# Relative-position bias on attention scores, followed by low-rank cross-head mixing

A Trainium2 kernel in raw Bass, and a series of changes to it. Each change is traced through the code, then its result is given.

The scores `x` (16 heads, 1024 by 1024) pass in nine regions of 8 or 15 eight-row tiles through three rotating homes in the SBUF tensor `homes`. GpSimd multiplies a log table by row scales into the `hidden` ring, the scalar engine applies the relu, the PE multiplies by `w2_blocks` into the PSUM tensor `bias`, and the vector engine adds that bias to x, the scalar engine a constant one in partitions 64 to 127 of the first 64 tiles. The PE then mixes heads per column with `mats_b` and per row with `mats_a` into the PSUM tensor `main`; column sums are copied to the home two places on, row sums are added there by `finish_tile`, and the scalar and sync queues store the result. The sync engine loads x pieces and matrix chunks. Hand-written semaphores order everything, among them `x_in`, `y_ready`, `unit_ready`, `main_ready`, `main_taken` and `out_done`.

## The inputs

The reference program's inputs, by name, type and shape:

~~~text
x: float32 [1, 16, 1024, 1024]
L0_conv_W1: float32 [1, 32]
L0_conv_b1: float32 [32]
L0_conv_W2: float32 [32, 16]
L0_conv_b2: float32 [16]
L0_conv_c: float32 []
L0_conv_L_multiplier: float32 []
L0_conv_init_L: float32 []
L1_conv_qw1: float32 [1, 1024, 1, 2, 16]
L1_conv_qw2: float32 [1, 1024, 1, 2, 16]
L1_conv_kw1: float32 [1, 1024, 1, 2, 16]
L1_conv_kw2: float32 [1, 1024, 1, 2, 16]
L1_conv_qdd: float32 [1, 1024, 1, 16]
L1_conv_kdd: float32 [1, 1024, 1, 16]
L1_conv_w: float32 [1, 16, 16]
~~~

## The kernel

This version passes the check below.

~~~python
import concourse.bass as bass
from concourse import mybir
F32 = mybir.dt.float32
ALU = mybir.AluOpType
ACT = mybir.ActivationFunctionType
P = 128
H = 16
S = 1024
W = 128
BLOCKS = S // W
GS = 2
GROUPS = BLOCKS // GS
GP = H * GS
HID = 32
SLOTS = P // HID
ROWS = 8
COLS = ROWS * W
COL_TILES = W // ROWS
BANK = 512
REGION_TILES = (8,) + (15,) * 8
REGIONS = len(REGION_TILES)
FIRST_TILE = [sum(REGION_TILES[:k]) for k in range(REGIONS)]
ALL_TILES = S // ROWS
HALF_TILES = ALL_TILES // 2
HOME_TILES = max(REGION_TILES)
HOMES = 3
STORE_PIECES = {8: (2, 3, 3), 15: (2, 3, 3, 3, 4)}
LOAD_PIECES = {8: (1, 3, 4), 15: (1, 3, 3, 3, 4, 1)}
PAIRS = 4
OPEN_PAIRS = 4
MIXING_PAIRS = 2
PORTIONS = (3, 3, 2)
LAST_PORTIONS = (2, 2)
CHUNK = 32
CHUNK_TILES = CHUNK // ROWS
CHUNKS = S // CHUNK
A_RING = 2
UNIT = 16
UNIT_TILES = UNIT // ROWS
UNITS = S // UNIT
A_UNIT = H * GS * UNIT
RING = 3
SETUP_TILES = 4
TURN_AT = 4
PART = S // 2
TABLE = S + W - 1
DMA = 16
BLOCK_ORDER = (0, 4, 1, 5, 2, 6, 3, 7)
PER_PIECE = BLOCKS * DMA
EPS = 1e-6
SMALL_SCRATCH = 256
def build(nc, x, W1, b1, W2, b2, c, L_mult, init_L, qw1, qw2, kw1, kw2, qdd, kdd, w, out):
    a_mats = nc.dram_tensor("a_mats", (CHUNKS, H, H, CHUNK), F32, kind="Internal").ap()
    b_mats = nc.dram_tensor("b_mats", (BLOCKS, H, H, W), F32, kind="Internal").ap()
    late_scales = nc.dram_tensor("late_scales", (P, PART), F32, kind="Internal").ap()
    from contextlib import ExitStack
    with ExitStack() as ctx:
        def sb(name, shape):
            return ctx.enter_context(nc.sbuf_tensor(name, shape, F32))
        def sem(name):
            return ctx.enter_context(nc.semaphore(name))
        homes = sb("homes", [P, HOMES * HOME_TILES * COLS])
        mats_b = sb("mats_b", [P, GS * H * W])
        mats_in = sb("mats_in", [P, A_RING * H * CHUNK])
        mats_a = sb("mats_a", [P, 2 * A_UNIT])
        own_block = sb("own_block", [P, GS])
        hidden = sb("hidden", [P, RING, COLS])
        log_table = sb("log_table", [P, TABLE])
        row_scale = sb("row_scale", [P, PART])
        w2_blocks = sb("w2_blocks", [P, 2, P // 2])
        w1_col = sb("w1_col", [P, 1])
        b1_col = sb("b1_col", [P, 1])
        b2_col = sb("b2_col", [P, 2])
        relu_b1 = sb("relu_b1", [P, 1])
        zero_col = sb("zero_col", [P, 1])
        slot_col = sb("slot_col", [P, 1])
        c_col = sb("c_col", [P, 1])
        thr_col = sb("thr_col", [P, 3])
        spare_0 = homes[:, (REGION_TILES[0] + 1) * COLS:HOME_TILES * COLS]
        spare_2 = homes[:, (2 * HOME_TILES + REGION_TILES[0]) * COLS:HOMES * HOME_TILES * COLS]
        comp = {"a": spare_2[:, 0:2048], "b": spare_2[:, 2048:4096]}
        term = {"a": spare_0[:, 0:2048], "b": spare_2[:, 4096:6144]}
        turned = term
        first = {"a": spare_2[:, 6144:6400], "b": spare_2[:, 6400:6656]}
        second = {"a": spare_2[:, 6656:6912], "b": spare_2[:, 6912:7168]}
        diag = {"a": spare_0[:, 2048:2176], "b": spare_0[:, 2176:2304]}
        w_eye = spare_0[:, 2304:2560]
        ident = spare_0[:, 2560:2688]
        w2_rows = spare_0[:, 2688:2704]
        scale_late = spare_0[:, 2816:2816 + PART]
        main = ctx.enter_context(nc.psum_tensor("main", [P, 2, COLS], F32))
        bias = ctx.enter_context(nc.psum_tensor("bias", [P, 2, COLS], F32))
        weights_in = {"a": sem("weights_in_a"), "b": sem("weights_in_b")}
        consts_in = sem("consts_in")
        w2_in = sem("w2_in")
        w1_in = sem("w1_in")
        b2_in = sem("b2_in")
        zeroed = sem("zeroed")
        mats_zeroed = sem("mats_zeroed")
        own_made = sem("own_made")
        indices_made = sem("indices_made")
        ident_made = sem("ident_made")
        dve_step = sem("dve_step")
        w2_placed = sem("w2_placed")
        logs_wanted = sem("logs_wanted")
        logs_made = sem("logs_made")
        tables_made = sem("tables_made")
        comp_made = sem("comp_made")
        scales_out = sem("scales_out")
        scales_in = sem("scales_in")
        mats_out = {"a": sem("mats_out_a"), "b": sem("mats_out_b")}
        relu_b1_made = sem("relu_b1_made")
        table_loaded = sem("table_loaded")
        const_bias_made = sem("const_bias_made")
        const_bias_read = sem("const_bias_read")
        x_in = [sem(f"x_in{q}") for q in range(PAIRS)]
        a_in = [sem(f"a_in{i}") for i in range(A_RING)]
        unit_ready = sem("unit_ready")
        b_in = sem("b_in")
        nd_ready = sem("nd_ready")
        hidden_ready = sem("hidden_ready")
        hidden_used = sem("hidden_used")
        y_ready = sem("y_ready")
        y_const_ready = sem("y_const_ready")
        main_ready = sem("main_ready")
        main_taken = [sem(f"main_taken{i}") for i in range(2)]
        out_done = [sem(f"out_done{i}") for i in range(5)]
        def tile_of(k, T):
            return FIRST_TILE[k] + T
        def groups_of(u):
            return 1 if u < HALF_TILES else 2
        def hidden_index(u, g):
            return u + max(0, u - HALF_TILES) + g
        def hidden_tile(u, g):
            return hidden[:, hidden_index(u, g) % RING, :]
        def turned_tile(part, half):
            return half if part == "b" else 2 + TURN_AT + half
        def b_tile(k, C):
            if k == 0:
                return 2 + C + (2 if C >= TURN_AT else 0)
            return SETUP_TILES + FIRST_TILE[k] + COL_TILES * k + C
        def a_tile(k, T):
            return SETUP_TILES + FIRST_TILE[k] + COL_TILES * (k + 1) + T
        def a_tile_of(u):
            k = max(r for r in range(REGIONS) if FIRST_TILE[r] <= u)
            return a_tile(k, u - FIRST_TILE[k])
        def emptied(i):
            return main_taken[i % 2], i // 2 + 1
        def bias_step(k, T):
            return 1 + T * (COL_TILES + REGION_TILES[k] - 3) // (REGION_TILES[k + 1] - 1)
        def bias_tile_at(k, s):
            if k + 1 < REGIONS:
                for T in range(REGION_TILES[k + 1]):
                    if bias_step(k, T) == s:
                        return T
            return None
        def place_of_row(u):
            k = max(r for r in range(REGIONS) if FIRST_TILE[r] <= u)
            return k, COL_TILES + u - FIRST_TILE[k]
        def place_of_bias(u):
            k = max(r for r in range(REGIONS) if FIRST_TILE[r] <= u)
            return (k - 1, bias_step(k - 1, u - FIRST_TILE[k])) if k else (-1, u)
        def place_of_unit(w):
            return place_of_row((w - 1) * UNIT_TILES - 1) if w >= 2 else (0, COL_TILES - 4)
        def chunk_behind(u):
            if u == 0:
                return A_RING
            v, odd = divmod(u + 2 * CHUNK_TILES + 1, CHUNK_TILES)
            return v if odd == 0 and A_RING < v < CHUNKS else None
        def steps(k):
            return range(COL_TILES + REGION_TILES[k])
        def piece_start(sizes, i):
            return sum(sizes[:i])
        def times(pieces, i, k):
            return sum(i < len(pieces[REGION_TILES[r]]) for r in range(k + 1))
        def store_pieces(k):
            return STORE_PIECES[REGION_TILES[k]]
        def load_pieces(k):
            return LOAD_PIECES[REGION_TILES[k]]
        def piece_of(sizes, T):
            return min(i for i in range(len(sizes)) if T < sum(sizes[:i + 1]))
        LOAD_ORDER = [(0, 0), (0, 1), (0, 2)] + [(1, i) for i in range(6)]
        for k in range(2, REGIONS):
            LOAD_ORDER += [(k, i) for i in range(6)]
        def wait_for_x(eng, k, T):
            i = piece_of(load_pieces(k), T)
            if T == piece_start(load_pieces(k), i):
                for landed in x_in:
                    eng.wait_ge(landed, (LOAD_ORDER.index((k, i)) + 1) * GS * DMA)
        low_half, high_half, whole = slice(0, P // 2), slice(P // 2, P), slice(0, P)
        def y_slot(k, T):
            return k % HOMES * HOME_TILES + T
        def x_slot(k, T):
            return (y_slot(k, T) + 1) % (HOMES * HOME_TILES)
        def mixed_slot(k, T):
            return (k + 2) % HOMES * HOME_TILES + T
        def y_rows(into, k, T, b):
            at = homes[into, y_slot(k, T) * COLS:y_slot(k, T) * COLS + COLS]
            return at.rearrange("p (j s b) -> p b j s", s=W, b=2)[:, b]
        def x_rows(of, k, T, b):
            at = homes[of, x_slot(k, T) * COLS:x_slot(k, T) * COLS + COLS]
            return at.rearrange("p (j b s) -> p b j s", s=W, b=2)[:, b]
        def mixed_columns(k, C):
            at = homes[:, mixed_slot(k, 0) * COLS:mixed_slot(k, REGION_TILES[k]) * COLS]
            return at.rearrange("p (t s) -> p t s", s=W)[:, :, C * ROWS:(C + 1) * ROWS]
        def column_sums(k, C):
            half = main[:, b_tile(k, C) % 2, :].rearrange("p (s t) -> p t s", s=ROWS)
            return half[:, 0:REGION_TILES[k] * ROWS, :]
        def of_block(tensor, pitch, b, offset, dims):
            start = (b // GS) * GP + b % GS
            return bass.AP(tensor, start * pitch + offset, [[GS * pitch, H]] + dims)
        def home_rows(b, slot, n):
            return of_block(homes, HOMES * HOME_TILES * COLS, b, slot * COLS, [[W, n], [1, W]])
        def store_block(eng, k, i, b):
            T, n = piece_start(store_pieces(k), i), store_pieces(k)[i] * ROWS
            t0 = tile_of(k, T) * ROWS
            return eng.dma_start(out[0, :, t0:t0 + n, b * W:(b + 1) * W], home_rows(b, mixed_slot(k, T), n))
        def is_last(k, i):
            return i == len(store_pieces(k)) - 1
        def portions_of(k, i):
            return LAST_PORTIONS if is_last(k, i) else PORTIONS
        def portion_blocks(k, i, p):
            sizes = portions_of(k, i)
            return BLOCK_ORDER[sum(sizes[:p]):sum(sizes[:p + 1])]
        def portions_at(k, s):
            found = []
            for r, step in ((k - 1, s + REGION_TILES[k - 1] if k else -1), (k, s - COL_TILES)):
                if r < 0:
                    continue
                for i in range(len(store_pieces(r))):
                    p = step - piece_start(store_pieces(r), i + 1)
                    if 0 <= p < len(portions_of(r, i)):
                        found.append((r, i, p))
            return found
        def rank_one(eng, part, i, dst):
            shape = [P, BLOCKS, H, H]
            u = first[part].rearrange("p (b i m) -> p b i m", b=BLOCKS, i=2)[:, :, i, :]
            v = second[part].rearrange("p (b i m) -> p b i m", b=BLOCKS, i=2)[:, :, i, :]
            return eng.tensor_tensor(dst.rearrange("p (b m n) -> p b m n", b=BLOCKS, m=H),
                                     u.unsqueeze(3).to_broadcast(shape), v.unsqueeze(2).to_broadcast(shape), ALU.mult)
        def diagonal(ap, blocks):
            return bass.AP(ap.tensor, ap.offset, [list(ap.ap[0]), [H * H, blocks], [H + 1, H]])
        block = ctx.enter_context(nc.Block())
        @block.sync
        def _(sp):
            def load_compact(part, v1, v2, vd):
                for dst, src in ((first[part], v1), (second[part], v2)):
                    sp.dma_start(dst.rearrange("p (b i) -> p b i", b=BLOCKS),
                                 src.rearrange("o (b p) g i m -> p (o b) (g i m)", p=P)).then_inc(weights_in[part], DMA)
                sp.dma_start(diag[part].rearrange("p (b m) -> p b m", b=BLOCKS),
                             vd.rearrange("o (b p) g m -> p (o b) (g m)", p=P)).then_inc(weights_in[part], DMA)
            def load_x(k, i):
                T, n = piece_start(load_pieces(k), i), load_pieces(k)[i]
                if k >= 1 and T + 1 >= HOME_TILES:
                    sp.wait_ge(out_done[0], times(STORE_PIECES, 0, k - 1) * PER_PIECE)
                elif k >= 2 and T + 1 < REGION_TILES[k - 2]:
                    left = piece_of(store_pieces(k - 2), min(T + n, REGION_TILES[k - 2] - 1))
                    sp.wait_ge(out_done[left], times(STORE_PIECES, left, k - 2) * PER_PIECE)
                t0 = tile_of(k, T) * ROWS
                for q in range(PAIRS):
                    earlier = LOAD_ORDER.index((k, i)) * PAIRS + q - (OPEN_PAIRS if k < 2 else MIXING_PAIRS)
                    if earlier >= 0:
                        sp.wait_ge(x_in[earlier % PAIRS], (earlier // PAIRS + 1) * GS * DMA)
                    for b in BLOCK_ORDER[q * GS:(q + 1) * GS]:
                        sp.dma_start(home_rows(b, x_slot(k, T), n * ROWS),
                                     x[0, :, t0:t0 + n * ROWS, b * W:(b + 1) * W]).then_inc(x_in[q], DMA)
            def load_mats_a(v):
                if v >= A_RING:
                    sp.wait_ge(unit_ready, (v - A_RING + 1) * (CHUNK // UNIT))
                for g in range(GROUPS):
                    src = bass.AP(a_mats.tensor, v * H * H * CHUNK, [[H * CHUNK, H], [0, GS], [1, H * CHUNK]])
                    sp.dma_start(mats_in[GP * g:GP * (g + 1), v % A_RING * H * CHUNK:(v % A_RING + 1) * H * CHUNK], src)\
                        .then_inc(a_in[v % A_RING], DMA)
            def load_mats_b():
                for b in range(BLOCKS):
                    sp.dma_start(of_block(mats_b, GS * H * W, b, b % GS * W, [[GS * W, H], [1, W]]),
                                 b_mats[b]).then_inc(b_in, DMA)
            def save_mats(part):
                for half in range(2):
                    taken, count = emptied(turned_tile(part, half))
                    sp.wait_ge(taken, count)
                    src = turned[part][:, half * COLS:(half + 1) * COLS]
                    m = slice(half * (H // 2), (half + 1) * (H // 2))
                    if part == "b":
                        dst = b_mats[:, m].rearrange("b m n j -> (m n) b j")
                        src = src.rearrange("p (b j) -> p b j", b=BLOCKS)
                    else:
                        dst = a_mats[:, m].rearrange("v m n e -> (m n) v e")
                        src = src.rearrange("p (v e) -> p v e", e=CHUNK)
                    sp.dma_start(dst, src).then_inc(mats_out[part], DMA)
            load_compact("b", kw1, kw2, kdd)
            load_x(0, 0)
            load_compact("a", qw1, qw2, qdd)
            sp.dma_start(w_eye, w.rearrange("g m n -> g (m n)").partition_broadcast(P)).then_inc(weights_in["a"], DMA)
            load_x(0, 1)
            load_x(0, 2)
            save_mats("b")
            sp.wait_ge(mats_out["b"], 2 * DMA)
            sp.wait_ge(mats_zeroed, 1)
            load_mats_b()
            for i in range(3):
                load_x(1, i)
            save_mats("a")
            load_x(1, 3)
            sp.wait_ge(mats_out["a"], 2 * DMA)
            for v in range(A_RING):
                load_mats_a(v)
            load_x(1, 4)
            sp.wait_ge(tables_made, 3)
            sp.dma_start(late_scales, scale_late).then_inc(scales_out, DMA)
            loaded = [3, 5] + [0] * (REGIONS - 2)
            for k in range(REGIONS):
                while k + 1 < REGIONS and loaded[k + 1] < 5:
                    load_x(k + 1, loaded[k + 1])
                    loaded[k + 1] += 1
                if k == 2:
                    sp.wait_ge(scales_out, DMA)
                    sp.wait_ge(nd_ready, PART // 2 // ROWS)
                    sp.dma_start(row_scale[:, 0:PART // 2], late_scales[:, 0:PART // 2]).then_inc(scales_in, DMA)
                if k == 4:
                    sp.wait_ge(nd_ready, PART // ROWS)
                    sp.dma_start(row_scale[:, PART // 2:], late_scales[:, PART // 2:]).then_inc(scales_in, DMA)
                for T in range(REGION_TILES[k]):
                    v = chunk_behind(tile_of(k, T))
                    if v is not None:
                        load_mats_a(v)
                    if k + 1 < REGIONS and T == min(6, REGION_TILES[k] - 4):
                        load_x(k + 1, 5)
                    if k + 2 < REGIONS and T in (7, 10, 13):
                        load_x(k + 2, loaded[k + 2])
                        loaded[k + 2] += 1
                last = len(store_pieces(k)) - 1
                taken, count = emptied(a_tile(k, REGION_TILES[k] - 1))
                sp.wait_ge(taken, count)
                for b in BLOCK_ORDER[sum(LAST_PORTIONS):]:
                    store_block(sp, k, last, b).then_inc(out_done[last], DMA)
            for i in range(5):
                sp.wait_ge(out_done[i], times(STORE_PIECES, i, REGIONS - 1) * PER_PIECE)
        @block.gpsimd
        def _(pool):
            nc.gpsimd.iota(log_table[:], pattern=[[1, TABLE]], base=-(W - 1), channel_multiplier=0,
                           allow_small_or_imprecise_dtypes=True).then_inc(indices_made, 1)
            pool.wait_ge(indices_made, 1)
            for q in range(SLOTS):
                nc.gpsimd.iota(slot_col[HID * q:HID * (q + 1), :], pattern=[[1, 1]], base=W * q,
                               channel_multiplier=0, allow_small_or_imprecise_dtypes=True).then_inc(indices_made, 1)
            pool.wait_ge(indices_made, SLOTS + 1)
            nc.gpsimd.memset(ident, 0.0).then_inc(ident_made, 1)
            pool.wait_ge(ident_made, 1)
            nc.gpsimd.affine_select(out=ident, in_=ident, compare_op=ALU.not_equal, fill=1.0, base=0,
                                    pattern=[[-1, P]], channel_multiplier=1).then_inc(ident_made, 1)
            pool.wait_ge(ident_made, 2)
            pool.wait_ge(tables_made, 1)
            pool.wait_ge(logs_made, 2)
            pool.wait_ge(own_made, 1)
            tile_of_hidden = [u for u in range(ALL_TILES) for g in range(groups_of(u))]
            spread = 0
            def spread_unit(w):
                v, half = divmod(w, CHUNK // UNIT)
                pool.wait_ge(a_in[v % A_RING], (v // A_RING + 1) * GROUPS * DMA)
                if w >= 2:
                    pool.wait_ge(main_ready, a_tile_of((w - 1) * UNIT_TILES - 1) + 1)
                rows = mats_in[:, v % A_RING * H * CHUNK:(v % A_RING + 1) * H * CHUNK]\
                    .rearrange("p (n e) -> p n e", n=H)[:, :, half * UNIT:(half + 1) * UNIT]
                nc.gpsimd.tensor_tensor(
                    mats_a[:, w % 2 * A_UNIT:(w % 2 + 1) * A_UNIT].rearrange("p (n b e) -> p n b e", n=H, b=GS),
                    rows.unsqueeze(2).to_broadcast([P, H, GS, UNIT]),
                    bass.AP(own_block, 0, [[GS, P], [0, H], [1, GS], [0, UNIT]]), ALU.mult).then_inc(unit_ready, 1)
            for u in range(ALL_TILES):
                t0 = u * ROWS
                if t0 == W:
                    pool.wait_ge(tables_made, 2)
                if t0 == PART:
                    pool.wait_ge(scales_in, DMA)
                if t0 == PART + PART // 2:
                    pool.wait_ge(scales_in, 2 * DMA)
                for g in range(groups_of(u)):
                    h = hidden_index(u, g)
                    while h >= RING and spread < UNITS and place_of_unit(spread) <= place_of_bias(tile_of_hidden[h - RING]):
                        spread_unit(spread)
                        spread += 1
                    if h >= RING:
                        pool.wait_ge(hidden_used, h - RING + 1)
                    logs = log_table[:, t0 - SLOTS * W * g:t0 - SLOTS * W * g + ROWS]
                    scales = row_scale[:, t0 % PART:t0 % PART + ROWS]
                    nc.gpsimd.tensor_tensor(
                        hidden_tile(u, g).rearrange("p (j s) -> p j s", j=ROWS),
                        bass.AP(logs.tensor, logs.offset, [list(logs.ap[0]), [1, ROWS], [1, W]]),
                        bass.AP(scales.tensor, scales.offset, [list(scales.ap[0]), [1, ROWS], [0, W]]),
                        ALU.mult).then_inc(nd_ready, 1)
            while spread < UNITS:
                spread_unit(spread)
                spread += 1
        @block.scalar
        def _(act):
            act.dma_start(c_col[:], c.partition_broadcast(P)).then_inc(consts_in, DMA)
            act.dma_start(thr_col[:, 0:1], L_mult.partition_broadcast(P)).then_inc(consts_in, DMA)
            act.dma_start(thr_col[:, 1:2], init_L.partition_broadcast(P)).then_inc(consts_in, DMA)
            for col, vector in ((w1_col, W1), (b1_col, b1)):
                act.dma_start(col[:, 0:1], bass.AP(vector.tensor, vector.offset, [[0, SLOTS], [1, HID], [1, 1]]))\
                    .then_inc(w1_in, DMA)
            act.dma_start(w2_rows[:], bass.AP(W2.tensor, W2.offset, [[0, SLOTS], [H, HID], [1, H]])).then_inc(w2_in, DMA)
            for g in range(GROUPS):
                act.dma_start(b2_col[GP * g:GP * (g + 1), 0:1],
                              bass.AP(b2.tensor, b2.offset, [[1, H], [0, GS], [1, 1]])).then_inc(b2_in, DMA)
            act.wait_ge(zeroed, 1)
            nc.scalar.activation(relu_b1[:], zero_col[:], ACT.Ln, bias=1.0).then_inc(table_loaded, 1)
            act.wait_ge(logs_wanted, 1)
            nc.scalar.activation(row_scale[:, 0:W], row_scale[:, 0:W], ACT.Ln, bias=1.0, scale=c_col[:, 0:1])\
                .then_inc(logs_made, 1)
            act.wait_ge(logs_wanted, 2)
            nc.scalar.activation(log_table[:], log_table[:], ACT.Ln, bias=1.0, scale=c_col[:, 0:1]).then_inc(logs_made, 1)
            for part in (row_scale[:, W:], scale_late):
                nc.scalar.activation(part, part, ACT.Ln, bias=1.0, scale=c_col[:, 0:1]).then_inc(logs_made, 1)
            act.wait_ge(w1_in, 2 * DMA)
            act.wait_ge(table_loaded, 1)
            nc.scalar.activation(relu_b1[:], b1_col[:], ACT.Relu).then_inc(relu_b1_made, 1)
            nc.scalar.activation(mats_b[:], zero_col[:].to_broadcast([P, GS * H * W]), ACT.Copy)\
                .then_inc(mats_zeroed, 1)
            def make_hidden(u):
                for g in range(groups_of(u)):
                    act.wait_ge(nd_ready, hidden_index(u, g) + 1)
                    nc.scalar.activation(hidden_tile(u, g), hidden_tile(u, g), ACT.Relu, bias=b1_col[:, 0:1])\
                        .then_inc(hidden_ready, 1)
            def add_const_bias(k, T):
                if groups_of(tile_of(k, T)) == 2:
                    return
                wait_for_x(act, k, T)
                if tile_of(k, T):
                    act.wait_ge(y_const_ready, tile_of(k, T))
                for b in range(2):
                    add = nc.scalar.activation(y_rows(high_half, k, T, b), x_rows(high_half, k, T, b),
                                               ACT.Identity, bias=b2_col[high_half, 1:2])
                add.then_inc(y_const_ready, 1)
            def take_turned(part):
                for half in range(2):
                    i = turned_tile(part, half)
                    act.wait_ge(main_ready, i + 1)
                    nc.scalar.activation(turned[part][:, half * COLS:(half + 1) * COLS], main[:, i % 2, :], ACT.Copy)\
                        .then_inc(main_taken[i % 2], 1)
            def take_b(k, C):
                if k == 1 and C == 0:
                    act.wait_ge(mats_out["a"], 2 * DMA)
                    act.wait_ge(scales_out, DMA)
                act.wait_ge(main_ready, b_tile(k, C) + 1)
                nc.scalar.activation(mixed_columns(k, C), column_sums(k, C), ACT.Copy)\
                    .then_inc(main_taken[b_tile(k, C) % 2], 1)
            for T in range(REGION_TILES[0]):
                make_hidden(tile_of(0, T))
                if T == 0:
                    act.wait_ge(const_bias_read, 1)
                add_const_bias(0, T)
                if T == 2:
                    take_turned("b")
            for k in range(REGIONS):
                if k + 1 < REGIONS:
                    make_hidden(tile_of(k + 1, 0))
                for s in steps(k):
                    for r, i, p in portions_at(k, s):
                        if p == 0:
                            taken, count = emptied(a_tile(r, piece_start(store_pieces(r), i + 1) - 1))
                            act.wait_ge(taken, count)
                        for b in portion_blocks(r, i, p):
                            store_block(act, r, i, b).then_inc(out_done[i], DMA)
                    if s == TURN_AT and k == 0:
                        take_turned("a")
                    if s < COL_TILES and (k == 0 or s % 2 == 0):
                        take_b(k, s)
                    T = bias_tile_at(k, s)
                    if T is not None:
                        if T + 1 < REGION_TILES[k + 1]:
                            make_hidden(tile_of(k + 1, T + 1))
                        add_const_bias(k + 1, T)
            r = REGIONS - 1
            for i in range(len(store_pieces(r))):
                for p in range(len(portions_of(r, i))):
                    if piece_start(store_pieces(REGIONS - 1), i + 1) + p >= REGION_TILES[REGIONS - 1]:
                        if p == 0:
                            taken, count = emptied(a_tile(REGIONS - 1, piece_start(store_pieces(REGIONS - 1), i + 1) - 1))
                            act.wait_ge(taken, count)
                        for b in portion_blocks(r, i, p):
                            store_block(act, REGIONS - 1, i, b).then_inc(out_done[i], DMA)
        @block.vector
        def _(dve):
            counted = [0]
            def step(instruction):
                counted[0] += 1
                instruction.then_inc(dve_step, 1)
                dve.wait_ge(dve_step, counted[0])
            def absolute(ap):
                return dve.scalar_tensor_tensor(out=ap, in0=ap, scalar=-1.0, in1=ap, op0=ALU.mult, op1=ALU.max)
            dve.memset(zero_col[:], 0.0).then_inc(zeroed, 1)
            dve.memset(w2_blocks[:], 0.0).then_inc(zeroed, 1)
            dve.wait_ge(consts_in, 3 * DMA)
            step(absolute(c_col[:]))
            step(dve.tensor_tensor(thr_col[:, 2:3], thr_col[:, 0:1], thr_col[:, 1:2], ALU.mult))
            step(absolute(thr_col[:, 2:3]))
            dve.wait_ge(indices_made, SLOTS + 1)
            dve.tensor_scalar(row_scale[:, 0:W], log_table[:, W - 1:2 * W - 1], thr_col[:, 2:3], None, ALU.max)\
               .then_inc(logs_wanted, 1)
            step(dve.tensor_scalar(row_scale[:, W:], log_table[:, 2 * W - 1:W - 1 + PART], thr_col[:, 2:3], None, ALU.max))
            step(dve.tensor_scalar(scale_late, log_table[:, W - 1 + PART:], thr_col[:, 2:3], None, ALU.max))
            dve.tensor_scalar(log_table[:], log_table[:], slot_col[:, 0:1], 0.0, ALU.subtract, ALU.max)\
               .then_inc(logs_wanted, 1)
            def compact(part):
                dve.wait_ge(weights_in[part], DMA * (3 + (part == "a")))
                if part == "a":
                    eye = diagonal(w_eye, 1)
                    step(dve.tensor_scalar(eye, eye, 1.0, None, ALU.add))
                rank_one(dve, part, 0, comp[part])
                step(rank_one(dve, part, 1, term[part]))
                step(dve.tensor_tensor(comp[part], comp[part], term[part], ALU.add))
                if part == "a":
                    blocks = comp[part].rearrange("p (b f) -> p b f", b=BLOCKS)
                    step(dve.tensor_tensor(blocks, blocks, w_eye.unsqueeze(1).to_broadcast([P, BLOCKS, H * H]), ALU.add))
                on = diagonal(comp[part], BLOCKS)
                dve.tensor_tensor(on, on, diag[part].rearrange("p (b m) -> p b m", b=BLOCKS), ALU.add)\
                   .then_inc(comp_made, 1)
            def invert(scales):
                step(dve.tensor_scalar(scales, scales, EPS, None, ALU.add))
                step(dve.reciprocal(scales, scales))
                dve.tensor_scalar(scales, scales, w1_col[:, 0:1], None, ALU.mult).then_inc(tables_made, 1)
            dve.wait_ge(logs_made, 1)
            dve.wait_ge(w1_in, 2 * DMA)
            invert(row_scale[:, 0:W])
            dve.wait_ge(ident_made, 2)
            dve.tensor_reduce(own_block[:], ident.rearrange("p (q b) -> p b q", b=GS), mybir.AxisListType.X, ALU.add)\
               .then_inc(own_made, 1)
            dve.wait_ge(w2_in, DMA)
            dve.wait_ge(zeroed, 2)
            for q in range(SLOTS):
                at = q // GS * GP + q % GS
                rows_q = w2_rows[HID * q:HID * (q + 1), :]
                dve.tensor_copy(bass.AP(w2_blocks, HID * q * P + at, [[P, HID], [P // 2, 2], [GS, H]]),
                                rows_q.unsqueeze(1).to_broadcast([HID, 2, H])).then_inc(w2_placed, 1)
            compact("b")
            dve.wait_ge(b2_in, GROUPS * DMA)
            step(dve.tensor_copy(b2_col[:, 1:2], b2_col[:, 0:1]))
            dve.wait_ge(const_bias_made, 1)
            dve.tensor_tensor(b2_col[P // 2:, 1:2], b2_col[P // 2:, 0:1], bias[P // 2:, 1, 0:1], ALU.add)\
               .then_inc(const_bias_read, 1)
            dve.wait_ge(const_bias_read, 1)
            def take_b(k, C):
                if k == 1 and C == 1:
                    dve.wait_ge(mats_out["a"], 2 * DMA)
                    dve.wait_ge(scales_out, DMA)
                dve.wait_ge(main_ready, b_tile(k, C) + 1)
                dve.tensor_copy(mixed_columns(k, C), column_sums(k, C)).then_inc(main_taken[b_tile(k, C) % 2], 1)
            def finish_tile(k, T):
                if T == 0:
                    for C in range(COL_TILES - 2, COL_TILES):
                        taken, count = emptied(b_tile(k, C))
                        dve.wait_ge(taken, count)
                i = a_tile(k, T)
                dve.wait_ge(main_ready, i + 1)
                at = homes[:, mixed_slot(k, T) * COLS:mixed_slot(k, T + 1) * COLS]
                dve.tensor_tensor(at, main[:, i % 2, :], at, ALU.add).then_inc(main_taken[i % 2], 1)
            def falling(u, b, first_partition, partitions):
                return bass.AP(bias, first_partition * 2 * COLS + u % 2 * COLS + b * BANK + W - 1,
                               [[2 * COLS, partitions], [W, ROWS // 2], [-1, W]])
            def add_bias(k, T):
                u = tile_of(k, T)
                wait_for_x(dve, k, T)
                if u:
                    dve.wait_ge(y_ready, u)
                if u == HALF_TILES:
                    dve.wait_ge(y_const_ready, HALF_TILES)
                dve.wait_ge(hidden_used, hidden_index(u, groups_of(u) - 1) + 1)
                both = groups_of(u) == 2
                rows = whole if both else low_half
                for b in range(2):
                    add = dve.scalar_tensor_tensor(
                        out=y_rows(rows, k, T, b), in0=falling(u, b, 0 if both else b * (P // 2), P if both else P // 2),
                        scalar=b2_col[rows, 0:1], in1=x_rows(rows, k, T, b), op0=ALU.add, op1=ALU.add)
                add.then_inc(y_ready, 1)
            for T in range(REGION_TILES[0]):
                add_bias(0, T)
            compact("a")
            dve.wait_ge(logs_made, 4)
            for k in range(REGIONS):
                for s in steps(k):
                    if s >= COL_TILES:
                        finish_tile(k, s - COL_TILES)
                    elif k and not (s % 2 == 0):
                        take_b(k, s)
                    T = bias_tile_at(k, s)
                    if T is not None:
                        add_bias(k + 1, T)
                    if k == 0 and T == 1:
                        invert(row_scale[:, W:])
                    if k == 0 and T == 3:
                        invert(scale_late)
        @block.tensor
        def _(pe):
            def transposes(part):
                pe.wait_ge(comp_made, 1 + (part == "a"))
                for half in range(2):
                    i = turned_tile(part, half)
                    if i >= 2:
                        taken, count = emptied(i - 2)
                        pe.wait_ge(taken, count)
                    for b in range(BLOCKS):
                        at = (2 * b + half) * P
                        mm = pe.transpose(main[:, i % 2, b * P:(b + 1) * P], comp[part][:, at:at + P], ident)
                    mm.then_inc(main_ready, 1)
            pe.wait_ge(ident_made, 2)
            pe.wait_ge(w2_placed, SLOTS)
            pe.wait_ge(relu_b1_made, 1)
            pe.matmul(bias[high_half, 1, 0:1], w2_blocks[:, 1, :], relu_b1[:, 0:1], start=True, stop=True)\
              .then_inc(const_bias_made, 1)
            pe.wait_ge(const_bias_read, 1)
            def of_group(g):
                return slice(GP * g, GP * (g + 1))
            def staggered(j, g):
                return (j + (ROWS // 2) * (g % 2)) % ROWS
            def a_weights(g, w, row):
                pitch = 2 * A_UNIT
                return bass.AP(mats_a, GP * g * pitch + w % 2 * A_UNIT + row, [[pitch, GP], [UNIT, GP]])
            def b_weights(g, col):
                return bass.AP(mats_b, GP * g * GP * W + col, [[GP * W, GP], [W, GP]])
            def y_row(k, T, g, j):
                at = y_slot(k, T) * COLS + j // 2 * 2 * W
                return homes[of_group(g), at:at + 2 * W].rearrange("p (s b) -> p s b", b=2)[:, :, j % 2]
            def y_column(k, g, col):
                rows = homes[of_group(g), y_slot(k, 0) * COLS:y_slot(k, REGION_TILES[k]) * COLS]
                return rows.rearrange("p (j s b) -> p j s b", s=W, b=2)[:, :, col, :]
            def a_rows(k, T):
                i = a_tile(k, T)
                w, part = divmod(tile_of(k, T), UNIT_TILES)
                pe.wait_ge(unit_ready, w + 1)
                taken, count = emptied(i - 2)
                pe.wait_ge(taken, count)
                for n in range(ROWS):
                    for g in range(GROUPS):
                        j = staggered(n, g)
                        mm = pe.matmul(main[of_group(g), i % 2, j * W:(j + 1) * W], a_weights(g, w, part * ROWS + j),
                                       y_row(k, T, g, j), start=True, stop=True)
                mm.then_inc(main_ready, 1)
            def b_columns(k, C):
                i = b_tile(k, C)
                taken, count = emptied(i - 2)
                pe.wait_ge(taken, count)
                for n in range(ROWS):
                    for g in range(GROUPS):
                        j = staggered(n, g)
                        mm = pe.matmul(main[of_group(g), i % 2, j * W:j * W + REGION_TILES[k] * ROWS],
                                       b_weights(g, C * ROWS + j), y_column(k, g, C * ROWS + j), start=True, stop=True)
                mm.then_inc(main_ready, 1)
            def bias_tile(u):
                if u >= 2:
                    pe.wait_ge(y_ready, u - 1)
                groups = groups_of(u)
                pe.wait_ge(hidden_ready, hidden_index(u, groups - 1) + 1)
                for b in range(2):
                    for g in range(groups):
                        into = low_half if (g if groups == 2 else b) == 0 else high_half
                        rows = hidden_tile(u, g).rearrange("p (j b s) -> p b j s", s=W, b=2)[:, b]
                        mm = pe.matmul(bias[into, u % 2, b * BANK:(b + 1) * BANK], w2_blocks[:, g, :], rows,
                                       start=True, stop=True)
                        if b == 1:
                            mm.then_inc(hidden_used, 1)
            for T in range(REGION_TILES[0]):
                if T == 2:
                    transposes("b")
                bias_tile(tile_of(0, T))
            for k in range(REGIONS):
                pe.wait_ge(y_ready, tile_of(k, REGION_TILES[k]))
                if FIRST_TILE[k] < HALF_TILES:
                    pe.wait_ge(y_const_ready, min(HALF_TILES, tile_of(k, REGION_TILES[k])))
                if k == 0:
                    pe.wait_ge(b_in, PER_PIECE)
                for s in steps(k):
                    if k == 0 and s == TURN_AT:
                        transposes("a")
                    if s < COL_TILES:
                        b_columns(k, s)
                    else:
                        a_rows(k, s - COL_TILES)
                    T = bias_tile_at(k, s)
                    if T is not None:
                        bias_tile(tile_of(k + 1, T))
_INS = ["x", "L0_conv_W1", "L0_conv_b1", "L0_conv_W2", "L0_conv_b2", "L0_conv_c", "L0_conv_L_multiplier",
        "L0_conv_init_L", "L1_conv_qw1", "L1_conv_qw2", "L1_conv_kw1", "L1_conv_kw2", "L1_conv_qdd", "L1_conv_kdd",
        "L1_conv_w"]
def kernel(**inputs):
    import numpy as np
    import concourse.bacc as bacc
    from concourse.bass_utils import run_bass_kernel_spmd
    nc = bacc.Bacc("TRN2", target_bir_lowering=False, num_devices=1, dynamic_dma_scratch_size=SMALL_SCRATCH)
    arrays, args = {}, []
    for name in _INS:
        a = np.ascontiguousarray(inputs[name])
        if a.ndim < 2 and a.size == 1:
            a = a.reshape(1, 1)
        arrays[f"in_{name}"] = a
        args.append(nc.dram_tensor(f"in_{name}", a.shape, mybir.dt.from_np(a.dtype), kind="ExternalInput").ap())
    result = nc.dram_tensor("out_mixed", (1, H, S, S), F32, kind="ExternalOutput").ap()
    build(nc, *args, result)
    r = run_bass_kernel_spmd(nc, [arrays], core_ids=[0])
    return r.results[0]["out_mixed"]
~~~

## The check

Each version is built for the chip and then run in the instruction-level simulator with its race detector on. The run must end, and the outputs must be finite and agree with the reference within bounds. A version can fail by a data race (a PSUM bank conflict among them), a semaphore race, a deadlock, NaN or inf, wrong values, a read of memory that it has not written, or a refusal by the build. The simulator fills memory that was never written with NaN and refuses most reads of bytes that still belong to an earlier tile.

## Change 1, to the kernel above

~~~diff
--- before.py
+++ after.py
@@ -26,9 +26,6 @@
 HOMES = 3
 STORE_PIECES = {8: (2, 3, 3), 15: (2, 3, 3, 3, 4)}
 LOAD_PIECES = {8: (1, 3, 4), 15: (1, 3, 3, 3, 4, 1)}
-PAIRS = 4
-OPEN_PAIRS = 4
-MIXING_PAIRS = 2
 PORTIONS = (3, 3, 2)
 LAST_PORTIONS = (2, 2)
 CHUNK = 32
@@ -113,7 +110,7 @@
         table_loaded = sem("table_loaded")
         const_bias_made = sem("const_bias_made")
         const_bias_read = sem("const_bias_read")
-        x_in = [sem(f"x_in{q}") for q in range(PAIRS)]
+        x_in = [sem(f"x_in{i}") for i in range(6)]
         a_in = [sem(f"a_in{i}") for i in range(A_RING)]
         unit_ready = sem("unit_ready")
         b_in = sem("b_in")
@@ -179,14 +176,9 @@
             return LOAD_PIECES[REGION_TILES[k]]
         def piece_of(sizes, T):
             return min(i for i in range(len(sizes)) if T < sum(sizes[:i + 1]))
-        LOAD_ORDER = [(0, 0), (0, 1), (0, 2)] + [(1, i) for i in range(6)]
-        for k in range(2, REGIONS):
-            LOAD_ORDER += [(k, i) for i in range(6)]
-        def wait_for_x(eng, k, T):
+        def x_landed(k, T):
             i = piece_of(load_pieces(k), T)
-            if T == piece_start(load_pieces(k), i):
-                for landed in x_in:
-                    eng.wait_ge(landed, (LOAD_ORDER.index((k, i)) + 1) * GS * DMA)
+            return x_in[i], times(LOAD_PIECES, i, k) * PER_PIECE
         low_half, high_half, whole = slice(0, P // 2), slice(P // 2, P), slice(0, P)
         def y_slot(k, T):
             return k % HOMES * HOME_TILES + T
@@ -257,13 +249,9 @@
                     left = piece_of(store_pieces(k - 2), min(T + n, REGION_TILES[k - 2] - 1))
                     sp.wait_ge(out_done[left], times(STORE_PIECES, left, k - 2) * PER_PIECE)
                 t0 = tile_of(k, T) * ROWS
-                for q in range(PAIRS):
-                    earlier = LOAD_ORDER.index((k, i)) * PAIRS + q - (OPEN_PAIRS if k < 2 else MIXING_PAIRS)
-                    if earlier >= 0:
-                        sp.wait_ge(x_in[earlier % PAIRS], (earlier // PAIRS + 1) * GS * DMA)
-                    for b in BLOCK_ORDER[q * GS:(q + 1) * GS]:
-                        sp.dma_start(home_rows(b, x_slot(k, T), n * ROWS),
-                                     x[0, :, t0:t0 + n * ROWS, b * W:(b + 1) * W]).then_inc(x_in[q], DMA)
+                for b in BLOCK_ORDER:
+                    sp.dma_start(home_rows(b, x_slot(k, T), n * ROWS),
+                                 x[0, :, t0:t0 + n * ROWS, b * W:(b + 1) * W]).then_inc(x_in[i], DMA)
             def load_mats_a(v):
                 if v >= A_RING:
                     sp.wait_ge(unit_ready, (v - A_RING + 1) * (CHUNK // UNIT))
@@ -425,7 +413,8 @@
             def add_const_bias(k, T):
                 if groups_of(tile_of(k, T)) == 2:
                     return
-                wait_for_x(act, k, T)
+                landed, count = x_landed(k, T)
+                act.wait_ge(landed, count)
                 if tile_of(k, T):
                     act.wait_ge(y_const_ready, tile_of(k, T))
                 for b in range(2):
@@ -560,7 +549,8 @@
                                [[2 * COLS, partitions], [W, ROWS // 2], [-1, W]])
             def add_bias(k, T):
                 u = tile_of(k, T)
-                wait_for_x(dve, k, T)
+                landed, count = x_landed(k, T)
+                dve.wait_ge(landed, count)
                 if u:
                     dve.wait_ge(y_ready, u)
                 if u == HALF_TILES:
~~~

The change gives x loads one semaphore per piece index, `x_in[i]`, shared by all regions, and drops the limit on open loads from `load_x`, with `x_landed` supplying the counts awaited. Two things are to be checked: whether a count on `x_in[i]` is reached only once that region's piece has landed, and whether the remaining `out_done` waits keep `load_x` off slots of `homes` still in use.

Every `load_x(k, i)` raises `x_in[i]` by 8 × 16 = 128, and `x_landed` awaits the sum through region k. From region 2 on, pieces 0 to 4 come after `out_done` waits for region k-2, whose `finish_tile` calls end those store pieces at vector steps 17, 20, 23, 26 and 30 (17, 20 and 23 in region 0, where pieces 3 and 4 follow piece 2's wait); `add_bias(k - 1, ...)` awaited the same pieces by steps 1, 3, 9, 15 and 21. Piece 5 follows a store of region k-1. Region 0's pieces 0 and 1 are awaited before `take_turned("b")`, which `save_mats("b")` needs. Its piece 2 and the `b_mats` stores each use 16 engines; by the Trainium skill's "DMA: Bandwidth & Descriptors", an engine's increment lands after its earlier writes, so `mats_out["b"]` at 32 covers piece 2. No count mixes regions.

Tile T lands in slot T+1, where mixed tile T+1 of region k-2 lay. Load piece 0 lies in store piece 0. Load pieces 1 to 4 cover mixed tiles 2–4, 5–7, 8–10 and 11–14, exactly store pieces 1 to 4; in region 2, pieces 3 and 4 land instead on setup scratch, free once `mats_out["a"]` was awaited. Piece 5 takes the next home's slot 0 behind `out_done[0]`. The deleted waits named only `x_in`, so every slot keeps its guard.

Verdict: it passes the check.

Result: the version passed the check.

## Change 2, on top of change 1

~~~diff
--- before.py
+++ after.py
@@ -26,6 +26,7 @@
 HOMES = 3
 STORE_PIECES = {8: (2, 3, 3), 15: (2, 3, 3, 3, 4)}
 LOAD_PIECES = {8: (1, 3, 4), 15: (1, 3, 3, 3, 4, 1)}
+WINDOW = 4
 PORTIONS = (3, 3, 2)
 LAST_PORTIONS = (2, 2)
 CHUNK = 32
@@ -241,6 +242,7 @@
                                  src.rearrange("o (b p) g i m -> p (o b) (g i m)", p=P)).then_inc(weights_in[part], DMA)
                 sp.dma_start(diag[part].rearrange("p (b m) -> p b m", b=BLOCKS),
                              vd.rearrange("o (b p) g m -> p (o b) (g m)", p=P)).then_inc(weights_in[part], DMA)
+            begun = []
             def load_x(k, i):
                 T, n = piece_start(load_pieces(k), i), load_pieces(k)[i]
                 if k >= 1 and T + 1 >= HOME_TILES:
@@ -249,7 +251,11 @@
                     left = piece_of(store_pieces(k - 2), min(T + n, REGION_TILES[k - 2] - 1))
                     sp.wait_ge(out_done[left], times(STORE_PIECES, left, k - 2) * PER_PIECE)
                 t0 = tile_of(k, T) * ROWS
-                for b in BLOCK_ORDER:
+                for nth, b in enumerate(BLOCK_ORDER):
+                    begun.append((x_in[i], (times(LOAD_PIECES, i, k) - 1) * PER_PIECE + (nth + 1) * DMA))
+                    if k >= 2:
+                        landed, count = begun[-1 - WINDOW]
+                        sp.wait_ge(landed, count)
                     sp.dma_start(home_rows(b, x_slot(k, T), n * ROWS),
                                  x[0, :, t0:t0 + n * ROWS, b * W:(b + 1) * W]).then_inc(x_in[i], DMA)
             def load_mats_a(v):
~~~

The change records each x load in `begun` and, from region 2 on, makes the sync engine wait for the load `WINDOW` places earlier before starting another. Two things are to be checked: whether the counts in `begun` match the order in which `load_x` issues loads, and whether a partial count on `x_in[i]` identifies finished loads while others raising that semaphore are in flight.

`begun` receives one entry per block in the order of the `dma_start` calls, and the regions of a piece index come in ascending order. The entry `(times(LOAD_PIECES, i, k) - 1) * PER_PIECE + (nth + 1) * DMA` is the total after that load if loads finish in issue order. The first place holds in that sense.

The first call with k >= 2 is `load_x(2, 0)`, directly after piece (1, 5) in `begun`. Its first block awaits `begun[-5]`, the fifth of the eight blocks of (1, 5): `x_in[5]` at 0 + 5 × 16 = 80. Those eight loads were issued with no wait between them. The `out_done[0]` wait at 128 was already passed before them, and `unit_ready` at 6 needs the vector engine only through step 21, while `add_bias(1, 14)` awaits `x_in[5]` at step 22. All eight may still be open.

The Trainium skill's "DMA: Bandwidth & Descriptors" warns that loads in flight on one semaphore fill each other's count. The last five blocks reach 80 as well as the first five, which is a semaphore race. On a chip `out_done` and the full counts in `x_landed` would still guard the data.

Verdict: it fails with a semaphore race.

Result: the version failed with a semaphore race.

~~~text
SemaphoreRace: SP (I-178) waits for semaphore $130 x_in5 >= 80, which can be met by SP (I-163) (incremented it to 16), SP (I-164) (incremented it to 32), SP (I-165) (incremented it to 48), SP (I-166) (incremented it to 64), SP (I-167) (incremented it to 80) and also by SP (I-166) (incremented it to 64), SP (I-167) (incremented it to 80), SP (I-168) (incremented it to 96), SP (I-169) (incremented it to 112), SP (I-170) (incremented it to 128): on hardware the wait may pass after either.
~~~

## Change 3, on top of change 1

~~~diff
--- before.py
+++ after.py
@@ -25,9 +25,11 @@
 HOME_TILES = max(REGION_TILES)
 HOMES = 3
 STORE_PIECES = {8: (2, 3, 3), 15: (2, 3, 3, 3, 4)}
+LAST_STORES = (2, 3, 3, 3, 2, 1, 1)
 LOAD_PIECES = {8: (1, 3, 4), 15: (1, 3, 3, 3, 4, 1)}
+WINDOW = 4
 PORTIONS = (3, 3, 2)
-LAST_PORTIONS = (2, 2)
+SHARED_PORTIONS = (2, 2)
 CHUNK = 32
 CHUNK_TILES = CHUNK // ROWS
 CHUNKS = S // CHUNK
@@ -121,7 +123,7 @@
         y_const_ready = sem("y_const_ready")
         main_ready = sem("main_ready")
         main_taken = [sem(f"main_taken{i}") for i in range(2)]
-        out_done = [sem(f"out_done{i}") for i in range(5)]
+        out_done = [sem(f"out_done{i}") for i in range(len(LAST_STORES))]
         def tile_of(k, T):
             return FIRST_TILE[k] + T
         def groups_of(u):
@@ -169,16 +171,16 @@
         def piece_start(sizes, i):
             return sum(sizes[:i])
         def times(pieces, i, k):
-            return sum(i < len(pieces[REGION_TILES[r]]) for r in range(k + 1))
+            return sum(i < len(pieces(r)) for r in range(k + 1))
         def store_pieces(k):
-            return STORE_PIECES[REGION_TILES[k]]
+            return LAST_STORES if k == REGIONS - 1 else STORE_PIECES[REGION_TILES[k]]
         def load_pieces(k):
             return LOAD_PIECES[REGION_TILES[k]]
         def piece_of(sizes, T):
             return min(i for i in range(len(sizes)) if T < sum(sizes[:i + 1]))
         def x_landed(k, T):
             i = piece_of(load_pieces(k), T)
-            return x_in[i], times(LOAD_PIECES, i, k) * PER_PIECE
+            return x_in[i], times(load_pieces, i, k) * PER_PIECE
         low_half, high_half, whole = slice(0, P // 2), slice(P // 2, P), slice(0, P)
         def y_slot(k, T):
             return k % HOMES * HOME_TILES + T
@@ -207,10 +209,10 @@
             T, n = piece_start(store_pieces(k), i), store_pieces(k)[i] * ROWS
             t0 = tile_of(k, T) * ROWS
             return eng.dma_start(out[0, :, t0:t0 + n, b * W:(b + 1) * W], home_rows(b, mixed_slot(k, T), n))
-        def is_last(k, i):
-            return i == len(store_pieces(k)) - 1
+        def is_shared(k, i):
+            return k == REGIONS - 1 or i == len(store_pieces(k)) - 1
         def portions_of(k, i):
-            return LAST_PORTIONS if is_last(k, i) else PORTIONS
+            return SHARED_PORTIONS if is_shared(k, i) else PORTIONS
         def portion_blocks(k, i, p):
             sizes = portions_of(k, i)
             return BLOCK_ORDER[sum(sizes[:p]):sum(sizes[:p + 1])]
@@ -241,15 +243,20 @@
                                  src.rearrange("o (b p) g i m -> p (o b) (g i m)", p=P)).then_inc(weights_in[part], DMA)
                 sp.dma_start(diag[part].rearrange("p (b m) -> p b m", b=BLOCKS),
                              vd.rearrange("o (b p) g m -> p (o b) (g m)", p=P)).then_inc(weights_in[part], DMA)
+            begun = []
             def load_x(k, i):
                 T, n = piece_start(load_pieces(k), i), load_pieces(k)[i]
                 if k >= 1 and T + 1 >= HOME_TILES:
-                    sp.wait_ge(out_done[0], times(STORE_PIECES, 0, k - 1) * PER_PIECE)
+                    sp.wait_ge(out_done[0], times(store_pieces, 0, k - 1) * PER_PIECE)
                 elif k >= 2 and T + 1 < REGION_TILES[k - 2]:
                     left = piece_of(store_pieces(k - 2), min(T + n, REGION_TILES[k - 2] - 1))
-                    sp.wait_ge(out_done[left], times(STORE_PIECES, left, k - 2) * PER_PIECE)
+                    sp.wait_ge(out_done[left], times(store_pieces, left, k - 2) * PER_PIECE)
                 t0 = tile_of(k, T) * ROWS
-                for b in BLOCK_ORDER:
+                for nth, b in enumerate(BLOCK_ORDER):
+                    begun.append((x_in[i], (times(load_pieces, i, k) - 1) * PER_PIECE + (nth + 1) * DMA))
+                    if k >= 2:
+                        landed, count = begun[-1 - WINDOW]
+                        sp.wait_ge(landed, count)
                     sp.dma_start(home_rows(b, x_slot(k, T), n * ROWS),
                                  x[0, :, t0:t0 + n * ROWS, b * W:(b + 1) * W]).then_inc(x_in[i], DMA)
             def load_mats_a(v):
@@ -259,6 +266,11 @@
                     src = bass.AP(a_mats.tensor, v * H * H * CHUNK, [[H * CHUNK, H], [0, GS], [1, H * CHUNK]])
                     sp.dma_start(mats_in[GP * g:GP * (g + 1), v % A_RING * H * CHUNK:(v % A_RING + 1) * H * CHUNK], src)\
                         .then_inc(a_in[v % A_RING], DMA)
+            def store_upper(k, i):
+                taken, count = emptied(a_tile(k, piece_start(store_pieces(k), i + 1) - 1))
+                sp.wait_ge(taken, count)
+                for b in BLOCK_ORDER[sum(SHARED_PORTIONS):]:
+                    store_block(sp, k, i, b).then_inc(out_done[i], DMA)
             def load_mats_b():
                 for b in range(BLOCKS):
                     sp.dma_start(of_block(mats_b, GS * H * W, b, b % GS * W, [[GS * W, H], [1, W]]),
@@ -314,16 +326,17 @@
                         load_mats_a(v)
                     if k + 1 < REGIONS and T == min(6, REGION_TILES[k] - 4):
                         load_x(k + 1, 5)
+                    if k + 1 < REGIONS and T == REGION_TILES[k] - 2:
+                        store_upper(k, len(store_pieces(k)) - 1)
+                    if k == REGIONS - 1:
+                        for i in range(len(store_pieces(k))):
+                            if T == piece_start(store_pieces(k), i + 1) - 1:
+                                store_upper(k, i)
                     if k + 2 < REGIONS and T in (7, 10, 13):
                         load_x(k + 2, loaded[k + 2])
                         loaded[k + 2] += 1
-                last = len(store_pieces(k)) - 1
-                taken, count = emptied(a_tile(k, REGION_TILES[k] - 1))
-                sp.wait_ge(taken, count)
-                for b in BLOCK_ORDER[sum(LAST_PORTIONS):]:
-                    store_block(sp, k, last, b).then_inc(out_done[last], DMA)
-            for i in range(5):
-                sp.wait_ge(out_done[i], times(STORE_PIECES, i, REGIONS - 1) * PER_PIECE)
+            for i in range(len(out_done)):
+                sp.wait_ge(out_done[i], times(store_pieces, i, REGIONS - 1) * PER_PIECE)
         @block.gpsimd
         def _(pool):
             nc.gpsimd.iota(log_table[:], pattern=[[1, TABLE]], base=-(W - 1), channel_multiplier=0,
~~~

The change adds a `WINDOW` limit on x loads through `begun`, splits the last region's stores by `LAST_STORES`, and issues the sync engine's share through `store_upper`. Two things are to be checked: whether each count awaited from `begun` identifies a finished load while others raise the same `x_in[i]`, and whether both engines' stores cover each block once and match the `out_done` counts.

`load_x(2, 0)` is the first load with k >= 2. Its first four blocks await blocks 5 to 8 of piece (1, 5), `x_in[5]` at 80 to 128. Before them `store_upper(0, 2)` waited for row tile 7, which the vector engine empties at step 23, after `add_bias(1, 14)` awaited `x_in[5]` at 128 at step 22; those four waits are settled. The fifth block awaits the first block of its own piece: `x_in[0]` at (3 - 1) × 128 + 16 = 272. Regions 0 and 1 left 256, and four loads of (2, 0) are open, each adding 16. The fourth can bring 272 while the first is unfinished, so the count names no load: a semaphore race. A chip's data would stay guarded by `out_done` and the full counts of `x_landed`.

The scalar engine stores `BLOCK_ORDER[0:4]` of a shared piece as 2 + 2 and `store_upper` stores the other four, 8 × 16 = `PER_PIECE`. `LAST_STORES` sums to 15, and seven `out_done` semaphores match its seven pieces. The second place holds.

Verdict: it fails with a semaphore race.

Result: the version failed with a semaphore race.

~~~text
SemaphoreRace: SP (I-191) waits for semaphore $125 x_in0 >= 272, which can be met by SP (I-183) (incremented it to 272) and also by SP (I-189) (incremented it to 320): on hardware the wait may pass after either.
~~~
